# A change to a kernel

A Trainium2 kernel in raw Bass. Each change is traced through the code before it is run; then its result is given, and at the end why.

## The inputs

From the reference program:

~~~python
kernel_name = 'mk_conv_preact_d2_conv_nchw256_r2_909901'
_drawn_inputs = setup_inputs
def setup_inputs(seed: int=0):
    np.random.seed(seed)
    _w = jnp.asarray
    def _rec_inputs():
        import jax
        import jax.numpy as jnp
        _gk = jax.random.key(seed)
        x = -0.000125 + 0.9999 * jax.random.normal(jax.random.fold_in(_gk, 1), (2, 128, 128, 128), jnp.float32)
        return x
    x = _rec_inputs()
    def _L0_conv_setup():
        import jax, jax.numpy as jnp
        import numpy as np
        DIM = 128
        NUM_HEADS = 16
        WS = 8
        key = jax.random.key(seed)
        ks = jax.random.split(key, 6)
        B, C, H, W = (2, DIM, 128, 128)
        std = 1.0 / np.sqrt(C)
        x = jax.random.normal(ks[0], (B, C, H, W), dtype=jnp.float32)
        ac_w = jax.random.normal(ks[1], (C,), dtype=jnp.float32) * std
        ac_b = jax.random.normal(ks[2], (C,), dtype=jnp.float32) * 0.01
        qkv_w = jax.random.normal(ks[3], (3 * C, C), dtype=jnp.float32) * std
        proj_w = jax.random.normal(ks[4], (C, C), dtype=jnp.float32) * std
        proj_b = jax.random.normal(ks[5], (C,), dtype=jnp.float32) * 0.01
        return {'x': x, 'ac_w': ac_w, 'ac_b': ac_b, 'qkv_w': qkv_w, 'proj_w': proj_w, 'proj_b': proj_b}
    _L0_conv_all = _L0_conv_setup()
    _L0_conv_in = {k: v for k, v in _L0_conv_all.items() if k in ('ac_w', 'ac_b', 'qkv_w', 'proj_w', 'proj_b')}
    del _L0_conv_all
    def _L1_conv_setup():
        import jax, jax.numpy as jnp
        import numpy as np
        key = jax.random.key(seed)
        k1, k2, k3 = jax.random.split(key, 3)
        B, C, H, Wd = (16, 128, 56, 56)
        inp = jax.random.normal(k1, (B, C, H, Wd), dtype=jnp.float32)
        W = jax.random.normal(k2, (C, C, 3, 3), dtype=jnp.float32) / np.sqrt(C * 9)
        bias = jax.random.uniform(k3, (C, 1, 1), dtype=jnp.float32)
        return {'inp': inp, 'W': W, 'bias': bias}
    _L1_conv_all = _L1_conv_setup()
    _L1_conv_in = {k: v for k, v in _L1_conv_all.items() if k in ('W', 'bias')}
    del _L1_conv_all
    return {'x': x, 'L0_conv_ac_w': _L0_conv_in['ac_w'], 'L0_conv_ac_b': _L0_conv_in['ac_b'], 'L0_conv_qkv_w': _L0_conv_in['qkv_w'], 'L0_conv_proj_w': _L0_conv_in['proj_w'], 'L0_conv_proj_b': _L0_conv_in['proj_b'], 'L1_conv_W': _L1_conv_in['W'], 'L1_conv_bias': _L1_conv_in['bias']}
def setup_inputs(seed=0):
    import zlib
    import numpy as np
    out = dict(_drawn_inputs(seed))
    spreads = {}
    factors = {'L0_conv_ac_b': 40.345, 'L0_conv_proj_b': 5.661}
    for name, (base, spread) in spreads.items():
        noise = np.random.default_rng([zlib.crc32(name.encode()), seed]).standard_normal(out[name].shape)
        drawn = base * np.exp(spread * noise) if base else spread * noise
        out[name] = jnp.asarray(drawn.astype(out[name].dtype))
    for name, factor in factors.items():
        out[name] = (out[name] * factor).astype(out[name].dtype)
    return out
~~~

## The kernel

This version passes the check below. Parts that the changes do not touch are left out, as marked.

~~~python
from contextlib import ExitStack
import concourse.bass as bass
from concourse import mybir
F32 = mybir.dt.float32
F16 = mybir.dt.float16
ALU = mybir.AluOpType
ACT = mybir.ActivationFunctionType
AX = mybir.AxisListType
P = 128
BATCH = 2
C = 128
SIDE = 128
PIX = SIDE * SIDE
HEADS, HD, WS = 16, 8, 8
WIN = WS * WS
GROUPS, GC = 32, 4
EPS = 1e-5
UW = 8
UT = UW * WIN
# ... lines 20 to 33 stand in the diff
CONV_SCALE = 256.0
TINY = 1e-12
# ... lines 36 to 41 left out
ROW_TAPS = 3
MATS = PLANES * ROW_TAPS
LOADS = 8
# ... lines 45 to 58 stand in the diff
        w_hi = sb("w_hi", [P, 3, P], F16)
        w_lo = sb("w_lo", [P, 3, P], F16)
        pw = sb("pw", [P, P])
        c_hi = sb("c_hi", [P, MATS, P], F16)
        c_lo = sb("c_lo", [P, MATS, P], F16)
        ident = sb("ident", [P, P])
        share = sb("share", [P, P])
        vecs = sb("vecs", [P, 4])
        st = sb("st", [P, UNITS, 6])
        sc = sb("sc", [P, 24])
# ... lines 69 to 75 stand in the diff
            return work[:, at:at + n]
        aff = part(0, 512)
        gpre = part(512, 512)
        g32 = part(1024, 512)
        qk = part(1536, 1024).bitcast(F16).rearrange("p (s t) -> p s t", s=4)
        probs = part(2560, 2 * 1024).rearrange("p (s t) -> p s t", s=2)
        rec = [part(4608 + 32 * h, 32).rearrange("p (a e) -> p a e", e=2) for h in range(2)]
        o_n = [part(4672 + 256 * h, 256) for h in range(2)]
        o_t = part(5184, 512)
# ... lines 85 to 92 left out
        raw_proj = part(384, 128)
        raw_conv = part(640, C * TAPS).rearrange("p (i k) -> p i k", k=TAPS)
        mixed = part(1792, 2 * ROW_TAPS * C).rearrange("p (m k i) -> p m k i", m=2, k=ROW_TAPS)
        outer = part(2560, ROW_TAPS * C).rearrange("p (k i) -> p k i", k=ROW_TAPS)
        middle = part(2944, ROW_TAPS * C).rearrange("p (k i) -> p k i", k=ROW_TAPS)
        ones = work[0:2, 3328:3328 + P]
        ps = ctx.enter_context(nc.psum_tensor("ps", [P, 8, 512], F32))
# ... lines 100 to 106 stand in the diff
            names[name] = (s, per)
            return s
        aff_done = sem("aff_done"); gpre_done = sem("gpre_done"); g32_done = sem("g32_done")
        g_hi_done = sem("g_hi_done"); g_lo_done = sem("g_lo_done")
        q_done = sem("q_done"); k_done = sem("k_done"); v_done = sem("v_done")
        q_hi_done = sem("q_hi_done"); q_lo_done = sem("q_lo_done")
# ... lines 113 to 125 stand in the diff
        x_hi_done = sem("x_hi_done", PLANES); x_lo_done = sem("x_lo_done", PLANES)
        conv_done = sem("conv_done", PLANES); m0_out = sem("m0_out"); m1_out = sem("m1_out"); m2_out = sem("m2_out", 2)
        m3_out = sem("m3_out"); cadd_done = sem("cadd_done")
        out_done = sem("out_done", 16); next_in = sem("next_in", 16); nbn_done = sem("nbn_done")
        settled = sem("settled")
        w_in = sem("w_in"); x_in = [sem(f"x_in{i}") for i in range(LOADS)]; kept_done = sem("kept_done")
        pool_set = sem("pool_set"); pe_step = sem("pe_step"); act_step = sem("act_step")
        dve_step = sem("dve_step"); coef_ready = sem("coef_ready"); pads_zero = sem("pads_zero")
        aggr_done = sem("aggr_done"); gmean_done = sem("gmean_done"); dev_done = sem("dev_done")
        gvar_done = sem("gvar_done"); var_done = sem("var_done"); root_done = sem("root_done")
        amax_done = sem("amax_done"); diag_done = sem("diag_done"); scaled_done = sem("scaled_done")
# ... lines 137 to 139 left out
        def after(eng, s, unit, k=None):
            name = next(n for n, (h, _) in names.items() if h is s)
            per = names[name][1]
            eng.wait_ge(s, unit * per + (AHEAD * per + (per if k is None else k)))
            if eng is nc.sync:
                settle(eng)
        def settle(eng):
            eng.sem_inc(settled, 1)
        def pixels(u):
            return (u // ACROSS) * WS, (u % ACROSS) * UCOL
        block = ctx.enter_context(nc.Block())
        def iterations(eng, b, one, late=None):
# ... lines 152 to 167 stand in the diff
            with eng.Fori(0, (CUNITS - 4) // 2) as t:
                one(t * 2 + 2, 0, False, False)
                one(t * 2 + 3, 1, False, False)
            for t in range(CUNITS - 2, CUNITS):
                one(t, t % 2, False, t == CUNITS - 1)
        def peeled(i, k):
            return isinstance(i, int) and i == k
        def before_last(t):
            return 1 if peeled(t, CUNITS - 2) else 0
        def column(buf, s):
            return buf[:, :, s:s + SIDE - 1:2]
        def outputs(buf, s):
# ... lines 180 to 192 stand in the diff
            sp.dma_start(vecs[:, 3:4], conv_b.rearrange("c a b -> c (a b)")).then_inc(w_in, 16)
# ... lines 194 to 235 stand in the diff
                    after(sp, cadd_done, n)
                    after(sp, out_done, n - 1)
                    sp.dma_start(out[b, :, bass.ds(t * CROWS, CROWS), :], c_out[par][:, :, :]).then_inc(out_done, 16)
                def conv_one(t, par, top, bottom):
                    n = t + b * CUNITS
                    def refill(s, event):
                        sp.dma_start(img[:, bass.ds(s * CROWS, CROWS), :],
                                     x[b + 1, :, bass.ds(s * CROWS, CROWS), :]).then_inc(event, 16)
                    if b + 1 < BATCH and peeled(t, CUNITS - 2):
                        after(sp, cx_done, n + 1)
                        sp.wait_ge(kept_done, 2)
# ... lines 247 to 256 left out
                conv_units(sp, b, conv_one)
            after(sp, out_done, BATCH * CUNITS - 1)
        @block.gpsimd
        def _(pool):
            g = nc.gpsimd
            g.memset(ident[:, :], 0.0).then_inc(pool_set, 1)
            pool.wait_ge(pool_set, 1)
            g.memset(share[:, :], 1.0 / GC).then_inc(pool_set, 1)
# ... lines 265 to 308 stand in the diff
                        after(pool, res_done, n - 2)
                        g.tensor_tensor(here, here, res.rearrange("p (r c) -> p r c", r=WS), ALU.add).then_inc(x1_done, 1)
                def last_unit():
                    residual(CUNITS - 1, b * CUNITS - 1, 1, kept[1])
                iterations(pool, b, one, late=last_unit if b else None)
# ... lines 314 to 348 left out
        def _(act):
# ... lines 350 to 357 left out
            a.copy(w_hi[:, :, :], ps[:, 0, 0:3 * P].rearrange("p (t d) -> p t d", t=3)).then_inc(act_step, 1)
            act.wait_ge(pe_step, 4)
            a.copy(pw[:, :], ps[:, 1, 0:P]).then_inc(act_step, 1)
# ... lines 361 to 370 stand in the diff
                def one(i, m, on):
                    n = i + b * UNITS
                    def exps(d, p):
                        after(act, st_done, d, p + 1)
# ... lines 375 to 388 stand in the diff
                        after(act, q_done, n + 2)
                        after(act, q_sent, n + 1)
                        a.copy(qk[:, 1, :], ps[:, GA, :]).then_inc(q_hi_done, 1)
                    if "R" in on:
                        after(act, proj_done, n - 2)
                        after(act, x1_done, n - 3)
# ... lines 395 to 414 stand in the diff
                        row, col = pixels(i + 4)
                        if peeled(i, -4):
                            act.wait_ge(coef_ready, 2 * b + 1)
                            after(act, x_lo_done, b * CUNITS - 1)
# ... lines 419 to 437 stand in the diff
                    after(act, conv_done, n, 2)
                    after(act, out_done, n - 2)
                    a.activation(outputs(c_out[par], 1), ps[:, PLANES * par + 1, :], ACT.Identity,
                                 scale=ws[:, R_CONV:R_CONV + 1], bias=vecs[:, 3:4]).then_inc(m1_out, 1)
                def conv_one(t, par, top, bottom):
                    n = t + b * CUNITS
                    def normed(t, n, r0, r1):
                        after(act, even_planes, n - 1)
                        after(act, odd_planes, n - 1)
                        a.activation(cx[:, r0:r1, 1:1 + SIDE], img[:, bass.ds(t * CROWS - 1 + r0, r1 - r0), :],
                                     ACT.Identity, scale=cf[:, C_SLOPE:C_SLOPE + 1], bias=cf[:, C_OFF:C_OFF + 1]).then_inc(cx_done, 1)
                    def high(i, n):
                        after(act, (even_planes, odd_planes)[i % 2], n, i // 2 + 1)
                        after(act, conv_done, n - 1, i + 1)
                        a.copy(x_hi[:, i, :, :], plane[i]).then_inc(x_hi_done, 1)
# ... lines 453 to 469 left out
        def _(dve):
            v = nc.vector
            chain = [0]
            def link(ins):
# ... lines 474 to 485 stand in the diff
            link(v.reciprocal(ws[:, 6:8], am[:, 6:8]))
            for col, src, f in ((S_QKV, ws[:, 6:7], QKV_SCALE), (S_CONV, ws[:, 7:8], CONV_SCALE),
                                (R_QKV, am[:, 6:7], 1.0 / QKV_SCALE), (R_CONV, am[:, 7:8], 1.0 / CONV_SCALE)):
                link(v.tensor_scalar(ws[:, col:col + 1], src, f, None, ALU.mult))
            link(v.tensor_scalar(ws[:, 5:6], ws[:, R_QKV:R_QKV + 1], HD ** -0.5, None, ALU.mult))
# ... lines 491 to 502 left out
            for i in range(UNITS):
                if i % 4 == 0 and i <= 12:
                    if i == 0:
                        hi, lo, src = w_hi[:, :, :], w_lo[:, :, :], ps[:, 0, 0:3 * P]
                        dve.wait_ge(act_step, 1)
                    else:
                        j = i // 4 - 1
                        hi, lo, src = c_hi[:, 4 * j:4 * j + 4, :], c_lo[:, 4 * j:4 * j + 4, :], ps[:, 2 + j, :]
                        dve.wait_ge(act_step, 3 + j)
                    link(v.tensor_tensor(lo, src.rearrange("p (t d) -> p t d", d=P), hi, ALU.subtract))
                dve.wait_ge(x_in[i * LOADS // UNITS], 16)
                stats = v.bn_stats(st[:, i, :], flat[:, i * UT:(i + 1) * UT])
            link(stats)
            def norm(k):
# ... lines 517 to 526 left out
                v.tensor_scalar(gv, ps[:, NORM, 1:2], EPS, None, ALU.add).then_inc(var_done, 1)
# ... lines 528 to 535 left out
            for b in range(BATCH):
# ... lines 537 to 544 left out
                def one(i, m, on):
                    n = i + b * UNITS
                    def divide(d, h):
                        bank = ps[:, PV_B + h, 0:2 * HP * VC].rearrange("p (a c) -> p a c", c=VC)
                        after(dve, pv_done, d, 2 * h + 2)
                        v.reciprocal(rec[h], bank[:, :, 2 * HD:VC]).then_inc(rec_done, 1)
                        after(dve, rec_done, d, h + 1)
                        after(dve, ot_done, d - 1, h + 1)
                        v.tensor_tensor(o_n[h].rearrange("p (a e d) -> p a e d", e=2, d=HD),
                                        bank[:, :, 0:2 * HD].rearrange("p a (e d) -> p a e d", e=2),
                                        rec[h].unsqueeze(3).broadcast_to([P, 2 * HP, 2, HD]), ALU.mult).then_inc(o_done, 1)
                    def row_max(p):
# ... lines 557 to 564 stand in the diff
                    if "D" in on:
                        after(dve, m_hi_done, n)
                        v.scalar_tensor_tensor(out=m_pair[:, 1, :], in0=ps[0:PAIRS * HEADS, M_B, 0:P], scalar=1.0 / PAIR_MAX,
                                               in1=m_pair[:, 0, :], op0=ALU.mult, op1=ALU.subtract).then_inc(m_lo_done, 1)
# ... lines 569 to 584 stand in the diff
                    if "R" in on:
                        row, col = pixels(i - 2)
# ... lines 587 to 589 left out
                    if "C" in on:
                        row_max(3)
                    if "G" in on:
# ... lines 593 to 595 left out
                        v.scalar_tensor_tensor(out=gpre.rearrange("p (r c) -> p r c", r=WS),
# ... lines 597 to 599 left out
                                               op0=ALU.subtract, op1=ALU.mult).then_inc(gpre_done, 1)
# ... lines 601 to 618 left out
                def outputs_of(n, par, steps=(0, 1, 2, 3)):
                    for step in steps:
                        m, to, old, col, event = sums_of[step]
                        after(dve, (m1_out, m0_out, m0_out, m2_out)[step], n)
                        after(dve, conv_done, n, m + 1)
                        v.scalar_tensor_tensor(out=outputs(c_out[par], to), in0=ps[:, PLANES * par + m, :],
                                               scalar=ws[:, col:col + 1], in1=outputs(c_out[par], old),
                                               op0=ALU.mult, op1=ALU.add).then_inc(event, 1)
                def conv_one(t, par, top, bottom):
                    n = t + b * CUNITS
                    def even_plane(k, t, n):
# ... lines 630 to 637 left out
                        v.tensor_tensor(plane[2 * k], column(cx, a), column(cx, c), ALU.subtract).then_inc(even_planes, 1)
                    def low(i, n):
                        after(dve, x_hi_done, n, i + 1)
                        v.tensor_tensor(x_lo[:, i, :, :], plane[i], x_hi[:, i, :, :], ALU.subtract).then_inc(x_lo_done, 1)
# ... lines 642 to 681 left out
                if b + 1 < BATCH:
                    after(dve, nbn_done, CUNITS - 1)
# ... lines 684 to 690 stand in the diff
            t_.matmul(ps[:, 0, 0:2], ones[:, :], am[0:2, 4:6], start=True, stop=True).then_inc(pe_step, 1)
            pe.wait_ge(scaled_done, 1)
            for k in range(3):
                mm = t_.transpose(ps[:, 0, k * P:(k + 1) * P], raw_qkv[:, k, :], ident[:, :])
            mm.then_inc(pe_step, 1)
            mm = t_.transpose(ps[:, 1, 0:P], raw_proj, ident[:, :])
            mm.then_inc(pe_step, 1)
            pe.wait_ge(scaled_done, 2)
            for q in range(MATS):
                i, k = divmod(q, ROW_TAPS)
                src = mixed[:, i - 1, k, :] if i in (1, 2) else raw_conv[:, :, 3 * k + (0 if i == 0 else 2)]
                mm = t_.transpose(ps[:, 2 + q // 4, (q % 4) * P:(q % 4 + 1) * P], src, ident[:, :])
                if q % 4 == 3:
                    mm.then_inc(pe_step, 1)
            def norm_mean(k):
                pe.wait_ge(aggr_done, k + 1)
                t_.matmul(ps[:, NORM, 0:1], share[:, :], sc[:, 0:1], start=True, stop=True).then_inc(gmean_done, 1)
            def norm_variance(k):
                pe.wait_ge(dev_done, k + 1)
                t_.matmul(ps[:, NORM, 1:2], share[:, :], sc[:, 3:4], start=True, stop=True).then_inc(gvar_done, 1)
            def three(o, lhs_hi, lhs_lo, rhs_hi, rhs_lo, first=True, last=True):
                t_.matmul(o, lhs_hi, rhs_hi, start=first, stop=False)
                t_.matmul(o, lhs_lo, rhs_hi, start=False, stop=False)
                return t_.matmul(o, lhs_hi, rhs_lo, start=False, stop=last)
            norm_mean(0)
            norm_variance(0)
            for b in range(BATCH):
# ... lines 718 to 757 stand in the diff
                        after(pe, exp_done, d, p + 1)
                        if p == 0:
                            after(pe, v_out, d)
                        if p % 2 == 0:
                            after(pe, o_done, d - 1, p // 2 + 1)
                        if p == 2 and "D" in on:
                            after(pe, m_lo_done, d + 1)
# ... lines 765 to 773 stand in the diff
                        after(pe, o_done, d, h + 1)
                        for a in range(2):
                            mm = t_.transpose(ps[:, GA, h * 256 + a * P:h * 256 + a * P + P], o_n[h][:, a * P:a * P + P],
                                              ident[:, :])
                        mm.then_inc(ot_done, 1)
# ... lines 779 to 839 stand in the diff
                norm_variance(2 * b + 1)
                def conv_one(t, par, top, bottom):
                    n = t + b * CUNITS
                    for i in range(PLANES):
# ... lines 844 to 846 left out
                        for k in range(ROW_TAPS):
                            q = i * ROW_TAPS + k
                            mm = three(ps[:, bank, :], c_hi[:, q, :], c_lo[:, q, :],
                                       x_hi[:, i, k:k + CROWS, :], x_lo[:, i, k:k + CROWS, :],
                                       first=(k == 0), last=(k == ROW_TAPS - 1))
                        mm.then_inc(conv_done, 1)
# ... lines 853 to 876 left out
~~~

## The check

Each version is built for the chip and then run in the instruction-level simulator with its race detector on. The run must end, and the outputs must be finite and agree with the reference within bounds. A version can fail by a data race, a semaphore race, a deadlock, NaN or inf, wrong values, a read of memory that it has not written, or a refusal by the build. The simulator fills memory that was never written with NaN and refuses most reads of bytes that still belong to an earlier tile.

## Change 1, to the kernel above

~~~diff
--- before.py
+++ after.py
@@ -20,14 +20,16 @@
 UCOL = UW * WS
 ACROSS = SIDE // UCOL
 UNITS = PIX // UT
-HG, HJ = 4, 4
+HR, HG, HJ = 2, 4, 2
 PAIRS = UW // 2
 PARTS = 3
 ROWS = HJ * HD * PARTS
-MROWS = 2 * HJ
+HROWS = HD * PARTS
 HP = HEADS // 2
 VC = 2 * HD + 2
 BUFS = 3
+TWO = 2
+TURN = 6
 G_MAX = 6.0
 PAIR_MAX = 4096.0
 QKV_SCALE = PAIR_MAX / (G_MAX * C)
@@ -45,14 +47,15 @@
 AHEAD = 4
 def build(nc, x, ac_w, ac_b, qkv_w, proj_w, proj_b, conv_w, conv_b, out):
     stackd = nc.dram_tensor("stack_scratch", [BUFS, 2, P, PARTS, UT], F16, kind="Internal").ap()
-    maxd = nc.dram_tensor("max_scratch", [BUFS, PAIRS * HEADS, 2, P], F16, kind="Internal").ap()
     ctx = ExitStack()
     with ctx:
         def sb(name, shape, dt=F32):
             return ctx.enter_context(nc.sbuf_tensor(name, shape, dt))
         img = sb("img", [P, SIDE, SIDE])
-        q_stack = sb("q_stack", [P, BUFS, HG, UT], F16)
-        k_stack = sb("k_stack", [P, BUFS, HG, HJ, UT], F16)
+        q_pl = sb("q_pl", [P, TWO, HG, UT], F16)
+        k_bd = sb("k_bd", [P, TWO, HG, HJ, UT], F16)
+        k_pl = sb("k_pl", [P, TWO, HG, UT], F16)
+        q_bd = sb("q_bd", [P, TWO, HG, HJ, UT], F16)
         v_ext = sb("v_ext", [P, BUFS, UW, HP, VC])
         g_hi = sb("g_hi", [P, BUFS, UT], F16)
         g_lo = sb("g_lo", [P, BUFS, UT], F16)
@@ -69,7 +72,7 @@
         cf = sb("cf", [P, 12])
         am = sb("am", [P, 8])
         ws = sb("ws", [P, 8])
-        m_all = sb("m_all", [P, 2, HG, PAIRS, HJ])
+        m_all = sb("m_all", [P, 2, HEADS, PAIRS])
         m_pair = sb("m_pair", [PAIRS * HEADS, 2, P], F16)
         work = sb("work", [P, 8468])
         def part(at, n):
@@ -100,7 +103,6 @@
         S_B, ST_B, PV_B, GA, GB = 0, 2, 4, 6, 7
         M_B = PV_B + 1
         NORM = 0
-        mask4 = sb("mask4", [P, HJ])
         names = {}
         def sem(name, per=1):
             s = ctx.enter_context(nc.semaphore(name))
@@ -113,13 +115,14 @@
         k_hi_done = sem("k_hi_done"); k_lo_done = sem("k_lo_done")
         v_out = sem("v_out", 2)
         q_sent = sem("q_sent", 32); k_sent = sem("k_sent", 32)
-        q_in = sem("q_in", 16); k_in = sem("k_in", 64)
+        qc_in = sem("qc_in", 32); kc_in = sem("kc_in", 64)
+        qd_in = sem("qd_in", 64); kd_in = sem("kd_in", 32)
         s_done = sem("s_done", 4); max_done = sem("max_done", 4)
         mt_done = sem("mt_done"); m_hi_done = sem("m_hi_done"); m_lo_done = sem("m_lo_done")
-        m_sent = sem("m_sent", 16); m_in = sem("m_in", 16)
+        m_in = sem("m_in", 64)
         st_done = sem("st_done", 4); exp_done = sem("exp_done", 4); pv_done = sem("pv_done", 4)
         rec_done = sem("rec_done", 2); o_done = sem("o_done", 2)
-        ot_done = sem("ot_done", 2); ot_out = sem("ot_out", 2)
+        ot_done = sem("ot_done", 2); ot_out = sem("ot_out")
         proj_done = sem("proj_done"); res_done = sem("res_done"); x1_done = sem("x1_done")
         bn_done = sem("bn_done")
         cx_done = sem("cx_done"); even_planes = sem("even_planes", 2); odd_planes = sem("odd_planes", 2)
@@ -152,16 +155,16 @@
             def active(i):
                 return {s for s, lead in (("G", 4), ("H", 3), ("B", 2), ("C", 1), ("D", 0), ("E", -1), ("R", -2))
                         if 0 <= i + lead < UNITS}
-            first, turns = 2, (UNITS - 6) // BUFS
+            first, turns = 2, (UNITS - 6) // TURN
             for i in range(-4, first):
                 if i == -2 and late:
                     late()
-                one(i, i % BUFS, active(i))
+                one(i, i % TURN, active(i))
             with eng.Fori(0, turns) as t:
-                for k in range(BUFS):
-                    one(t * BUFS + (first + k), (first + k) % BUFS, active(first))
-            for i in range(first + turns * BUFS, UNITS + 2):
-                one(i, i % BUFS, active(i))
+                for k in range(TURN):
+                    one(t * TURN + (first + k), (first + k) % TURN, active(first))
+            for i in range(first + turns * TURN, UNITS + 2):
+                one(i, i % TURN, active(i))
         def conv_units(eng, b, one):
             one(0, 0, True, False)
             one(1, 1, False, False)
@@ -180,13 +183,15 @@
             return buf.rearrange("p r (c e) -> p (r c) e", e=2)[:, :, s]
         def v_heads(e):
             rows = slice(64 * e, 64 * e + 64)
-            return ps[rows, GB, :].rearrange("p (a d) -> p a d", d=HD)
+            return ps[rows, GA, :].rearrange("p (a d) -> p a d", d=HD)
         A_SLOPE, A_OFF, A_MEAN, C_SLOPE, C_OFF = 0, 1, 2, 3, 4
         S_QKV, S_CONV, R_QKV, R_CONV, R_EXP, R_RES, R_MINUS = 0, 1, 2, 3, 4, 5, 6
         @block.sync
         def _(sp):
             sp.dma_start(raw_qkv, qkv_w.rearrange("(t d) c -> d t c", t=3)).then_inc(w_in, 16)
-            sp.dma_start(raw_proj, proj_w).then_inc(w_in, 16)
+            for c in range(2):
+                sp.dma_start(raw_proj.rearrange("o (a j c d) -> o a j c d", j=HJ, c=2, d=HD)[:, :, :, c, :],
+                             proj_w.rearrange("o (a c j d) -> o a c j d", c=2, j=HJ, d=HD)[:, :, c, :, :]).then_inc(w_in, 16)
             sp.dma_start(raw_conv, conv_w.rearrange("o i h w -> o i (h w)")).then_inc(w_in, 16)
             for i, v in enumerate((ac_w, ac_b, proj_b)):
                 sp.dma_start(vecs[:, i:i + 1], v.rearrange("(c a) -> c a", a=1)).then_inc(w_in, 16)
@@ -194,42 +199,52 @@
             rows = SIDE // LOADS
             for i in range(LOADS):
                 sp.dma_start(img[:, rows * i:rows * i + rows, :], x[0, :, rows * i:rows * i + rows, :]).then_inc(x_in[i], 16)
-            sp.wait_ge(pool_set, 12)
-            sp.wait_ge(act_step, 9)
+            sp.wait_ge(pool_set, 10)
             for b in range(BATCH):
                 def one(i, m, on):
                     n = i + b * UNITS
-                    n_r = HD * PARTS
-                    def write(d, mb, which):
-                        lo, hi, into, sent = ((q_lo_done, q_hi_done, q_in, q_sent),
-                                              (k_lo_done, k_hi_done, k_in, k_sent))[which]
-                        after(sp, into, d - 1)
+                    def write(d, which):
+                        lo, hi, sent = ((q_lo_done, q_hi_done, q_sent), (k_lo_done, k_hi_done, k_sent))[which]
                         after(sp, lo, d)
                         after(sp, hi, d)
-                        to = stackd[mb, which]
+                        to = stackd[(m + 2) % BUFS, which]
                         sp.dma_start(to[:, 0:2, :], qk[:, 2 * which:2 * which + 2, :]).then_inc(sent, 16)
                         sp.dma_start(to[:, 2, :], qk[:, 1 + which, :]).then_inc(sent, 16)
+                    def plain(to, src, event):
+                        rows = src.rearrange("(r g a) s t -> r (a s) g t", r=HR, g=HG)
+                        for r in range(HR):
+                            sp.dma_start(to[64 * r:64 * r + ROWS, :, :], rows[r]).then_inc(event, 16)
+                    def spread(to, src, event):
+                        rows = src.rearrange("(r g j d) s t -> r j (d s) g t", r=HR, g=HG, j=HJ)
+                        for r in range(HR):
+                            for j in range(HJ):
+                                at = 64 * r + HROWS * j
+                                sp.dma_start(to[at:at + HROWS, :, j, :], rows[r, j]).then_inc(event, 16)
                     if "D" in on:
-                        after(sp, m_in, n - 1)
                         after(sp, m_hi_done, n)
                         after(sp, m_lo_done, n)
-                        sp.dma_start(maxd[m], m_pair[:, :, :]).then_inc(m_sent, 16)
-                        after(sp, m_sent, n)
-                        after(sp, st_done, n - BUFS)
-                        sp.dma_start(q_stack[ROWS:ROWS + MROWS, m, :, :].rearrange("r g (p t) -> r (g p) t", p=PAIRS),
-                                     maxd[m].rearrange("(a j) s t -> (j s) a t", j=HJ)).then_inc(m_in, 16)
+                        after(sp, st_done, n - TWO)
+                        for r in range(HR):
+                            for k in range(2):
+                                at = 64 * r + ROWS + k
+                                sp.dma_start(q_bd[at:at + 1, m % TWO, :, :, :].rearrange("o g j (p t) -> o (g j p) t", p=PAIRS),
+                                             m_pair[32 * r:32 * r + 32, k, :]).then_inc(m_in, 16)
                     if "B" in on:
-                        d, mb = n + 2, (m + 2) % BUFS
-                        k_rows = stackd[mb, 1].rearrange("(g j d) s t -> j (d s) g t", g=HG, j=HJ)
-                        write(d, mb, 0)
-                        write(d, mb, 1)
-                        after(sp, q_sent, d)
-                        after(sp, st_done, d - BUFS)
-                        sp.dma_start(q_stack[0:ROWS, mb, :, :],
-                                     stackd[mb, 0].rearrange("(g r) s t -> (r s) g t", g=HG)).then_inc(q_in, 16)
-                        after(sp, k_sent, d)
-                        for j in range(HJ):
-                            sp.dma_start(k_stack[n_r * j:n_r * j + n_r, mb, :, j, :], k_rows[j]).then_inc(k_in, 16)
+                        after(sp, qd_in, n)
+                        after(sp, kd_in, n)
+                        write(n + 2, 1)
+                        write(n + 2, 0)
+                        after(sp, kc_in, n + 1)
+                        after(sp, qc_in, n + 1)
+                        after(sp, k_sent, n + 2)
+                        after(sp, s_done, n)
+                        spread(k_bd[:, m % TWO, :, :, :], stackd[(m + 2) % BUFS, 1], kc_in)
+                        after(sp, q_sent, n + 2)
+                        plain(q_pl[:, m % TWO, :, :], stackd[(m + 2) % BUFS, 0], qc_in)
+                    if "C" in on:
+                        after(sp, st_done, n + 1 - TWO)
+                        spread(q_bd[:, (m + 1) % TWO, :, :, :], stackd[(m + 1) % BUFS, 0], qd_in)
+                        plain(k_pl[:, (m + 1) % TWO, :, :], stackd[(m + 1) % BUFS, 1], kd_in)
                 iterations(sp, b, one)
                 def store(t, par):
                     n = t + b * CUNITS
@@ -265,44 +280,37 @@
             pool.wait_ge(pool_set, 2)
             g.memset(ones[:, :], 1.0).then_inc(pool_set, 1)
             pool.wait_ge(pool_set, 3)
-            g.memset(mask4[ROWS:P, :], -PAIR_MAX).then_inc(pool_set, 1)
+            g.memset(m_all[:, 1, :, :], 0.0).then_inc(pool_set, 1)
             pool.wait_ge(pool_set, 4)
-            g.memset(m_all[:, 1, :, :, :], 0.0).then_inc(pool_set, 1)
-            pool.wait_ge(pool_set, 5)
             g.affine_select(out=ident[:, :], in_=ident[:, :], compare_op=ALU.not_equal, fill=1.0,
                             base=0, pattern=[[-1, P]], channel_multiplier=1).then_inc(pool_set, 1)
-            pool.wait_ge(pool_set, 6)
+            pool.wait_ge(pool_set, 5)
             sv = share[:, :].rearrange("p (a c) -> p a c", c=GC)
             g.affine_select(out=sv, in_=sv, compare_op=ALU.is_ge, fill=0.0,
                             base=0, pattern=[[-GC, GROUPS], [0, GC]], channel_multiplier=1).then_inc(pool_set, 1)
-            pool.wait_ge(pool_set, 7)
-            mv = mask4[ROWS:P, :]
-            g.affine_select(out=mv, in_=mv, compare_op=ALU.is_ge, fill=0.0,
-                            base=0, pattern=[[-2, HJ]], channel_multiplier=1).then_inc(pool_set, 1)
-            pool.wait_ge(pool_set, 8)
+            pool.wait_ge(pool_set, 6)
             g.affine_select(out=sv, in_=sv, compare_op=ALU.is_ge, fill=0.0,
                             base=GC - 1, pattern=[[GC, GROUPS], [0, GC]], channel_multiplier=-1).then_inc(pool_set, 1)
+            pool.wait_ge(pool_set, 7)
+            g.memset(k_bd[:, :, :, :, :].bitcast(F32), 0.0).then_inc(pool_set, 1)
+            pool.wait_ge(pool_set, 8)
+            g.memset(q_bd[:, :, :, :, :].bitcast(F32), 0.0).then_inc(pool_set, 1)
             pool.wait_ge(pool_set, 9)
-            g.affine_select(out=mv, in_=mv, compare_op=ALU.is_ge, fill=0.0,
-                            base=1, pattern=[[2, HJ]], channel_multiplier=-1).then_inc(pool_set, 1)
+            g.memset(k_pl[:, :, :, :], -PAIR_MAX).then_inc(pool_set, 1)
             pool.wait_ge(pool_set, 10)
-            g.memset(k_stack[:, :, :, :, :].bitcast(F32), 0.0).then_inc(pool_set, 1)
+            g.memset(v_ext[:, :, :, :, :], 0.0).then_inc(pool_set, 1)
             pool.wait_ge(pool_set, 11)
-            g.memset(q_stack[ROWS:P, :, :, :], 0.0).then_inc(pool_set, 1)
-            pool.wait_ge(pool_set, 12)
-            g.memset(v_ext[:, :, :, :, :], 0.0).then_inc(pool_set, 1)
-            pool.wait_ge(pool_set, 13)
             ve = v_ext[:, :, :, :, :].rearrange("p m w h v -> p (m w h) v")
             g.memset(ve[0:64, :, 2 * HD:2 * HD + 1], 1.0).then_inc(pool_set, 1)
-            pool.wait_ge(pool_set, 14)
+            pool.wait_ge(pool_set, 12)
             g.memset(ve[64:P, :, 2 * HD + 1:VC], 1.0).then_inc(pool_set, 1)
-            pool.wait_ge(pool_set, 15)
+            pool.wait_ge(pool_set, 13)
             for b in range(BATCH):
                 def one(i, m, on):
                     n = i + b * UNITS
                     if "H" in on:
                         after(pool, g_hi_done, n + 3)
-                        g.tensor_tensor(g_lo[:, m, :], g32, g_hi[:, m, :], ALU.subtract).then_inc(g_lo_done, 1)
+                        g.tensor_tensor(g_lo[:, m % BUFS, :], g32, g_hi[:, m % BUFS, :], ALU.subtract).then_inc(g_lo_done, 1)
                     if "R" in on:
                         row, col = pixels(i - 2)
                         here = img[:, bass.ds(row, WS), bass.ds(col, UCOL)]
@@ -361,10 +369,6 @@
             for j in range(MATS // 4):
                 act.wait_ge(pe_step, 5 + j)
                 a.copy(c_hi[:, 4 * j:4 * j + 4, :], ps[:, 2 + j, :].rearrange("p (t d) -> p t d", d=P)).then_inc(act_step, 1)
-            act.wait_ge(pool_set, 11)
-            for j in range(HJ):
-                rows = k_stack[ROWS:ROWS + MROWS, :, :, j, :].rearrange("p m g t -> p (m g) t")
-                a.activation(rows, rows, ACT.Identity, bias=mask4[ROWS:ROWS + MROWS, j:j + 1]).then_inc(act_step, 1)
             for b in range(BATCH):
                 root(2 * b)
                 act.preload_act_table_set("natural_log_exp_and_others")
@@ -375,14 +379,18 @@
                         after(act, pv_done, d, p - 1)
                         a.activation(probs[:, p % 2, :], ps[:, ST_B:ST_B + 2, :].rearrange("p w t -> p (w t)"), ACT.Exp,
                                      scale=ws[:, R_EXP:R_EXP + 1]).then_inc(exp_done, 1)
-                    def turned(d, h):
-                        after(act, ot_done, d, h + 1)
+                    def turned(d):
+                        after(act, ot_done, d)
                         after(act, proj_done, d - 1)
-                        a.copy(o_t[:, 256 * h:256 * h + 256], ps[:, GA, 256 * h:256 * h + 256]).then_inc(ot_out, 1)
+                        a.copy(o_t, ps[:, GA, :]).then_inc(ot_out, 1)
                     if "D" in on:
                         after(act, mt_done, n)
-                        after(act, m_sent, n - 1)
+                        after(act, m_in, n - 1)
                         a.mul(m_pair[:, 0, :], ps[0:PAIRS * HEADS, M_B, 0:P], 1.0 / PAIR_MAX).then_inc(m_hi_done, 1)
+                    if "B" in on:
+                        after(act, k_done, n + 2)
+                        after(act, k_sent, n + 1)
+                        a.copy(qk[:, 2, :], ps[:, GB, :]).then_inc(k_hi_done, 1)
                     if "E" in on:
                         exps(n - 1, 2)
                     if "B" in on:
@@ -395,20 +403,23 @@
                         a.activation(res.rearrange("p (y n x) -> p n y x", y=WS, n=UW),
                                      ps[:, GB, :].rearrange("p (n y x) -> p n y x", y=WS, n=UW), ACT.Identity,
                                      scale=ws[:, R_QKV:R_QKV + 1], bias=vecs[:, 2:3]).then_inc(res_done, 1)
+                    if "E" in on:
+                        exps(n - 1, 3)
                     if "B" in on:
-                        after(act, k_done, n + 2)
-                        after(act, k_sent, n + 1)
-                        a.copy(qk[:, 2, :], ps[:, GB, :]).then_inc(k_hi_done, 1)
-                    if "E" in on:
-                        exps(n - 1, 3)
+                        mb = (m + 2) % BUFS
+                        if peeled(i, -2) and b == 0:
+                            act.wait_ge(pool_set, 13)
+                        after(act, v_done, n + 2)
+                        after(act, pv_done, n + 2 - BUFS)
+                        for e in range(2):
+                            a.copy(v_ext[64 * e:64 * e + 64, mb, :, :, HD * e:HD * e + HD].rearrange("p w h d -> p (w h) d"),
+                                   v_heads(e)).then_inc(v_out, 1)
                     if "H" in on:
                         after(act, g32_done, n + 3)
                         after(act, v_done, n)
                         if peeled(i, -2) and b:
                             after(act, cadd_done, b * CUNITS - 1)
-                        a.copy(g_hi[:, m, :], g32).then_inc(g_hi_done, 1)
-                    if "E" in on:
-                        turned(n - 1, 0)
+                        a.copy(g_hi[:, m % BUFS, :], g32).then_inc(g_hi_done, 1)
                     if "D" in on:
                         exps(n, 0)
                     if "G" in on:
@@ -419,19 +430,10 @@
                         after(act, gpre_done, n + 3)
                         a.activation(aff.rearrange("p (r c) -> p r c", r=WS), img[:, bass.ds(row, WS), bass.ds(col, UCOL)],
                                      ACT.Identity, scale=cf[:, A_SLOPE:A_SLOPE + 1], bias=cf[:, A_OFF:A_OFF + 1]).then_inc(aff_done, 1)
-                    if "B" in on:
-                        mb = (m + 2) % BUFS
-                        if peeled(i, -2) and b == 0:
-                            act.wait_ge(pool_set, 15)
-                        after(act, v_done, n + 2)
-                        after(act, pv_done, n + 2 - BUFS)
-                        for e in range(2):
-                            a.copy(v_ext[64 * e:64 * e + 64, mb, :, :, HD * e:HD * e + HD].rearrange("p w h d -> p (w h) d"),
-                                   v_heads(e)).then_inc(v_out, 1)
                     if "D" in on:
                         exps(n, 1)
                     if "E" in on:
-                        turned(n - 1, 1)
+                        turned(n - 1)
                 iterations(act, b, one, late=(lambda: first_out(b * CUNITS - 1, 1)) if b else None)
                 root(2 * b + 1)
                 def first_out(n, par):
@@ -474,12 +476,12 @@
                 chain[0] += 1
                 ins.then_inc(dve_step, 1)
                 dve.wait_ge(dve_step, chain[0])
-            dve.wait_ge(w_in, 16 * 7)
+            dve.wait_ge(w_in, 16 * 8)
             v.tensor_reduce(am[:, 0:1], raw_qkv, AX.XY, ALU.max, apply_absolute_value=True).then_inc(amax_done, 1)
             v.tensor_reduce(am[:, 1:2], raw_conv, AX.XY, ALU.max, apply_absolute_value=True).then_inc(amax_done, 1)
             dve.wait_ge(pe_step, 1)
             link(v.tensor_reduce(am[0:2, 2:3], ps[0:2, 0, 0:P], AX.X, ALU.max))
-            dve.wait_ge(pool_set, 6)
+            dve.wait_ge(pool_set, 5)
             v.tensor_scalar(am[0:2, 4:6], ident[0:2, 0:2], am[0:2, 2:3], None, ALU.mult).then_inc(diag_done, 1)
             dve.wait_ge(pe_step, 2)
             link(v.tensor_scalar(am[:, 6:8], ps[:, 0, 0:2], TINY, None, ALU.max))
@@ -557,8 +559,8 @@
                         after(dve, s_done, n + 1, p + 1)
                         if p == 0:
                             after(dve, mt_done, n)
-                        v.tensor_reduce(m_all[:, 0, :, p, :],
-                                        ps[:, S_B:S_B + 2, :].rearrange("p h (g j k) -> p (h g) j k", g=2, k=WIN), AX.X,
+                        v.tensor_reduce(m_all[:, 0, :, p],
+                                        ps[:, S_B:S_B + 2, :].rearrange("p r (a k) -> p (r a) k", k=WIN), AX.X,
                                         ALU.max).then_inc(max_done, 1)
                     if peeled(i, 0) and b:
                         after(dve, out_done, b * CUNITS - 1)
@@ -569,16 +571,15 @@
                     if "C" in on:
                         row_max(0)
                     if "B" in on:
+                        after(dve, k_hi_done, n + 2)
+                        v.tensor_tensor(qk[:, 3, :], ps[:, GB, :], qk[:, 2, :], ALU.subtract).then_inc(k_lo_done, 1)
+                    if "E" in on:
+                        divide(n - 1, 0)
+                    if "B" in on:
                         after(dve, q_hi_done, n + 2)
                         v.tensor_tensor(qk[:, 0, :], ps[:, GA, :], qk[:, 1, :], ALU.subtract).then_inc(q_lo_done, 1)
-                    if "E" in on:
-                        divide(n - 1, 0)
                     if "C" in on:
                         row_max(1)
-                    if "B" in on:
-                        after(dve, k_hi_done, n + 2)
-                        v.tensor_tensor(qk[:, 3, :], ps[:, GB, :], qk[:, 2, :], ALU.subtract).then_inc(k_lo_done, 1)
-                    if "C" in on:
                         row_max(2)
                     if "E" in on:
                         divide(n - 1, 1)
@@ -684,7 +685,7 @@
         @block.tensor
         def _(pe):
             t_ = nc.tensor
-            pe.wait_ge(pool_set, 10)
+            pe.wait_ge(pool_set, 7)
             pe.wait_ge(amax_done, 2)
             t_.transpose(ps[0:2, 0, 0:P], am[:, 0:2], ident[:, :]).then_inc(pe_step, 1)
             pe.wait_ge(diag_done, 1)
@@ -718,40 +719,44 @@
                 def one(i, m, on):
                     n = i + b * UNITS
                     mb = (m + 2) % BUFS
-                    mc = (m + 1) % BUFS
                     me = (m - 1) % BUFS
                     def project(which, bank, event):
                         three(ps[:, bank, :], w_hi[:, which, :], w_lo[:, which, :],
                               g_hi[:, mb, :], g_lo[:, mb, :]).then_inc(event, 1)
                     def v_rows():
-                        r_hi, r_lo = (r[:, 2, :].rearrange("p (h e d) -> p e h d", e=2, d=HD) for r in (w_hi, w_lo))
+                        r_hi, r_lo = (r[:, 2, :].rearrange("p (a c x) -> p a c x", c=2, x=HJ * HD) for r in (w_hi, w_lo))
                         for w in range(UW):
                             tok = slice(w * WIN, (w + 1) * WIN)
                             l_hi, l_lo = g_hi[:, mb, tok], g_lo[:, mb, tok]
                             for k, (lhs, rhs) in enumerate(((l_hi, r_hi), (l_lo, r_hi), (l_hi, r_lo))):
                                 for e in range(2):
-                                    mm = t_.matmul(ps[64 * e:64 * e + 64, GB, tok], lhs, rhs[:, e, :, :],
+                                    mm = t_.matmul(ps[64 * e:64 * e + 64, GA, tok], lhs, rhs[:, :, e, :],
                                                    start=(k == 0), stop=(k == 2))
                         mm.then_inc(v_done, 1)
                     def scores(p):
                         after(pe, max_done, n + 1, p)
-                        for h in range(2):
-                            for gg in range(2):
-                                for w in range(2):
-                                    tok = slice((2 * p + w) * WIN, (2 * p + w + 1) * WIN)
-                                    mm = t_.matmul(ps[64 * w:64 * w + 64, S_B + h, gg * 256:gg * 256 + 256],
-                                                   q_stack[0:ROWS, mc, 2 * h + gg, tok],
-                                                   k_stack[0:ROWS, mc, 2 * h + gg, :, tok], start=True, stop=True)
+                        settle(pe)
+                        for g in range(HG):
+                            for w in range(2):
+                                tok = slice((2 * p + w) * WIN, (2 * p + w + 1) * WIN)
+                                for r in range(HR):
+                                    rows = slice(64 * r, 64 * r + ROWS)
+                                    mm = t_.matmul(ps[64 * w:64 * w + 64, S_B + r, g * P:g * P + P],
+                                                   q_pl[rows, (m + 1) % TWO, g, tok], k_bd[rows, (m + 1) % TWO, g, :, tok],
+                                                   start=True, stop=True)
                         mm.then_inc(s_done, 1)
                     def scores_t(d, md, p):
                         after(pe, exp_done, d, p)
+                        settle(pe)
                         for w in range(2):
                             tok = slice((2 * p + w) * WIN, (2 * p + w + 1) * WIN)
-                            for hp in range(HP):
-                                g, j = hp // 2, 2 * (hp % 2)
-                                for e in range(2):
-                                    mm = t_.matmul(ps[64 * e:64 * e + 64, ST_B + w, hp * WIN:(hp + 1) * WIN],
-                                                   k_stack[:, md, g, j + e, tok], q_stack[:, md, g, tok],
+                            for g in range(HG):
+                                h, c = g // 2, g % 2
+                                for r in range(HR):
+                                    rows = slice(64 * r, 64 * r + ROWS + 2)
+                                    at = w * 256 + h * P
+                                    mm = t_.matmul(ps[64 * c:64 * c + 64, ST_B + r, at:at + P],
+                                                   k_pl[rows, md % TWO, g, tok], q_bd[rows, md % TWO, g, :, tok],
                                                    start=True, stop=True)
                         mm.then_inc(st_done, 1)
                     def weigh(d, md, p):
@@ -765,9 +770,9 @@
                         for hp in range(HP):
                             col = (p % 2) * HP * VC + hp * VC
                             for w in range(2):
-                                at = w * HP * WIN + hp * WIN
+                                at = (hp // 4) * 512 + w * 256 + (hp % 4) * WIN
                                 mm = t_.matmul(ps[64 * w:64 * w + 64, PV_B + p // 2, col:col + VC],
-                                               probs[:, p % 2, at:at + WIN], v_ext[:, md, 2 * p + w, hp, :],
+                                               probs[:, p % 2, at:at + WIN], v_ext[:, md % BUFS, 2 * p + w, hp, :],
                                                start=True, stop=True)
                         mm.then_inc(pv_done, 1)
                     def turn(d, h):
@@ -779,61 +784,65 @@
                     def output(d):
                         after(pe, ot_out, d)
                         t_.matmul(ps[:, GB, :], pw[:, :], o_t, start=True, stop=True).then_inc(proj_done, 1)
-                    if "C" in on:
-                        after(pe, q_in, n + 1)
-                        after(pe, k_in, n + 1)
-                        scores(0)
-                    if "E" in on:
-                        weigh(n - 1, me, 1)
+                    me = (m - 1) % TURN
                     if "B" in on:
                         after(pe, g_lo_done, n + 2)
-                        after(pe, q_lo_done, n + 1)
-                        after(pe, ot_out, n - 2)
+                        after(pe, res_done, n - 3)
+                        if "R" not in on:
+                            after(pe, k_lo_done, n + 1)
                         if peeled(i, -2) and b:
                             after(pe, m3_out, b * CUNITS - 1)
+                        project(1, GB, k_done)
+                    if "C" in on:
+                        after(pe, qc_in, n + 1)
+                        after(pe, kc_in, n + 1)
+                        scores(0)
+                    if "E" in on:
+                        weigh(n - 1, me, 1)
+                        scores_t(n - 1, me, 2)
+                    if "B" in on:
+                        after(pe, v_out, n + 1)
+                        after(pe, ot_out, n - 2)
                         project(0, GA, q_done)
-                    if "E" in on:
-                        scores_t(n - 1, me, 2)
-                    if "R" in on:
-                        if "C" in on:
-                            after(pe, v_out, n + 1)
-                        output(n - 2)
                     if "C" in on:
                         scores(1)
                     if "E" in on:
                         weigh(n - 1, me, 2)
+                    if "R" in on:
+                        if "B" in on:
+                            after(pe, k_lo_done, n + 2)
+                        after(pe, res_done, n - 3)
+                        output(n - 2)
+                    if "E" in on:
+                        scores_t(n - 1, me, 3)
                     if "B" in on:
-                        after(pe, v_out, n + 1)
-                        after(pe, res_done, n - 2)
-                        project(1, GB, k_done)
-                    if "E" in on:
-                        scores_t(n - 1, me, 3)
-                        if "B" in on:
-                            after(pe, q_lo_done, n + 2)
-                        after(pe, ot_out, n - 2)
-                        turn(n - 1, 0)
+                        after(pe, q_lo_done, n + 2)
+                        v_rows()
                     if "C" in on:
                         scores(2)
                     if "E" in on:
                         weigh(n - 1, me, 3)
                     if "D" in on:
                         after(pe, m_in, n)
+                        after(pe, qd_in, n)
+                        after(pe, kd_in, n)
                         scores_t(n, m, 0)
-                    if "B" in on:
-                        after(pe, k_lo_done, n + 2)
-                        v_rows()
+                    if "E" in on:
+                        if "B" in on:
+                            after(pe, v_out, n + 2)
+                        after(pe, ot_out, n - 2)
+                        turn(n - 1, 0)
                     if "C" in on:
                         scores(3)
                     if "D" in on:
                         weigh(n, m, 0)
                         scores_t(n, m, 1)
                     if "E" in on:
-                        after(pe, ot_out, n - 1, 1)
                         turn(n - 1, 1)
                     if "C" in on:
                         after(pe, o_done, n - 1)
                         after(pe, max_done, n + 1)
-                        t_.transpose(ps[:, M_B, 0:P], m_all[:, :, :, :, :].rearrange("p e g a j -> p (e g a j)"),
+                        t_.transpose(ps[:, M_B, 0:P], m_all[:, :, :, :].rearrange("p e h a -> p (e h a)"),
                                      ident[:, :]).then_inc(mt_done, 1)
                 iterations(pe, b, one)
                 norm_mean(2 * b + 1)
~~~

### Trace

1. Hunks in order.
- Constants: HJ 4→2, HR=2, HROWS=24, ROWS=48, TWO=2, TURN=6.
- Buffers: `maxd`, `q_stack`, `k_stack` and `mask4` go; `q_pl`, `k_bd`, `k_pl`, `q_bd` come; `m_all` is reshaped.
- Semaphores: `qc_in`/`kc_in`/`qd_in`/`kd_in`; `m_in` is 64 per unit; `ot_out` is 1.
- `iterations`: period 6.
- `v_heads`: GB→GA; `raw_proj` is loaded permuted by two DMAs.
- sync: new plain and spread loads, with max rows written straight from `m_pair`.
- gpsimd: memsets renumbered to 13.
- ACT, DVE: k before q, v copy earlier, one `turned`.
- PE: row-tiled scores (banks 0/1) and transposed scores (banks 2/3), and a new order on GA/GB (6/7).

2. Space. The old stacks are 12288+49152 = 61440 bytes per partition. The new ones are 8192+16384+8192+16384 = 49152. `m_all` stays at 128 floats. It shrinks.

3. Period. UNITS = 32, turns = 26//6 = 4, so the loop covers i = 2..25 and i = 26..33 is unrolled. At i = 25 the G lead gives 29 < 32, so all stages are legal. m = i mod 6 gives the right slot modulo 3 and modulo 2. The first `me` uses BUFS, but `me = (m - 1) % TURN` replaces it before any use.

4. Initial contents. pool_set: ident 1, share 2, ones 3, m_all 4, selects 5–7, k_bd 8, q_bd 9, k_pl 10, v_ext 11–13. Sync waits for 10, PE for 7, DVE for 5, ACT for 13 before the v copy. `w_in` counts 1+2+1+3+1 = 8, matching `16 * 8`.

5. Head layout. Channels are (r g j d), so head = 8r+2g+j. `plain` puts row (j·8+d)·3+s, and `spread` puts 24j+3d+s: the same order. Parts are lo,hi,hi for q against hi,lo,hi for k. Scores land at bank r, column g·128+j·64; the reduction gives h = 8r+2g+j. Transposed scores use g = 2h+c: partition half c, column w·256+h·128+j·64. `weigh` reads (hp//4)·512+w·256+(hp%4)·64 with hp = 4r+2h+j, the same place. V columns `(a c x)` with a = 4, x = 16 give 64 columns per c, in order (a,j,d). The projection rows are permuted (a j c d), matching `o_n`. Values close.

6. Max rows. `m_pair` row h·4+p; r takes 32 rows, which are (g j p). The destination view is [1,32,128] and the source [32,128]: equal counts in equal order, but of different rank. Whether the builder wants equal rank is not shown. Rows 48 and 49 of each half of `k_pl` hold −4096, against max/4096 in hi and lo parts: the product is −max.

7. PSUM row tiles. The Trainium skill's PSUM page says two TensorE writes from different row tiles into one bank collide. Here r=0 writes banks 0 and 2 and r=1 writes banks 1 and 3; w and c choose only partition halves and columns, not the bank. Closed.

8. GA. `project(0, GA, q_done)` waits for `v_out` n+1 and `ot_out` n-2. `v_rows` waits for `q_lo_done` n+2, and `turn` for `v_out` n+2. Every previous reader is waited for.

9. GB. Can k(n+2) overwrite an unread k(n+1)? For i ≥ 3, the previous iteration's output waited for `k_lo_done` of that unit. At i = 2, "R" is on, so `if "R" not in on` skips the wait, and i = 1 had no output. PE at i = 1 did wait for `q_lo_done` of unit 3 before `v_rows`, and DVE issues k_lo(3) before q_lo(3); the skill's PSUM page calls the VectorE queue strict FIFO. The last PSUM read therefore precedes. Closed.

10. Slot reuse. The spread for n+2 into `k_bd`/`q_pl` slot n%2 follows `after(sp, s_done, n)`, the last reader. q_bd/k_pl for n+1 follow `st_done` n-1. `stackd` slot (n+2)%3 last held n-1, whose q_bd/k_pl loads are covered by `qd_in`/`kd_in` n and whose other loads were waited for as `kc_in`/`qc_in` in iteration n-2. `m_pair` is rewritten after `m_in` n-1. Closed.

11. Cycles. At PE n: scores(1) needs row_max(0), weigh 2 needs exp 2, output needs k_lo, weigh 3 needs exp 3, and exp 3 precedes the v copy on ACT. DVE takes row_max(2) before divide 1, which needs weigh 3. Sync's C waits for st(n-1,3), issued before scores_t(n,0); that one uses loads issued an iteration earlier. No cycle.

12. One load in flight per semaphore? `m_in` n is issued after `m_hi_done` n, and ACT sets that after `m_in` n-1. `kc_in`/`qc_in` n+1 are waited for before the n+2 loads. For `qd_in`/`kd_in` the only sync wait is `after(sp, qd_in, n)`, inside `if "B" in on`. The issue is inside `if "C" in on`. B needs i+2 < 32, so its last i is 29; C's last is 30.

13. Run i = 30, batch 0. At i = 29 sync issues unit 30's four `qd_in` and two `kd_in` DMAs. At i = 30 B is off. Sync waits for m_hi/m_lo of 30 and st_done 28, then in C for `st_done` 29, and issues unit 31's loads. Does any of these imply unit 30's loads completed? `m_hi_done` 30 comes from the transpose ending PE iteration 29. `st_done` 29 comes from scores_t(29,3), which precedes `after(pe, qd_in, n)` with n = 30. Neither implies it.

14. PE waits for qd_in ≥ 30·64+5·64 = 2240, while unit 31's DMAs may add up to 64 to a count unit 30 has not finished; `kd_in` likewise. The skill's DMA page says that completion is not FIFO per issuing engine and that two DMAs in flight sharing a semaphore let the wait pass early. The store's `after(sp, out_done, n - 1)`, with two alternating `c_out` buffers, keeps exactly the one-in-flight discipline missing here. Batch 1 repeats it.

15. Weighing. Layout, banks, slots and order close. The unguarded tail is a semaphore race by ordering, though in time unit 30's loads have about an iteration's lead, so a check that only observes timing could miss it. The rank mismatch of step 6 is a smaller doubt. The forecast is a semaphore race on `qd_in`/`kd_in` at i = 30.

Verdict before the run: it fails with a semaphore race (chance of passing: 42 in 100).

### Result

The version failed with a semaphore race.

~~~text
SemaphoreRace: PE (I-10982) waits for semaphore $117 qd_in >= 2240, which can be met by SP (I-864) (incremented it to 2192), SP (I-865) (incremented it to 2208), SP (I-866) (incremented it to 2224), SP (I-867) (incremented it to 2240) and also by SP (I-882) (incremented it to 2256), SP (I-883) (incremented it to 2272), SP (I-884) (incremented it to 2288), SP (I-885) (incremented it to 2304): on hardware the wait may pass after either.
~~~

## Trying a fix

Steps 12 to 14 found this. `qd_in >= 2240` counts unit 30's I-864 to I-867; I-882 to I-885 belong to unit 31, issued at i = 30, where "B" and its wait are off. `kd_in` lacks the same wait there. "C" must wait for both before issuing.

~~~diff
--- before.py
+++ after.py
@@ -243,4 +243,6 @@
                         plain(q_pl[:, m % TWO, :, :], stackd[(m + 2) % BUFS, 0], qc_in)
                     if "C" in on:
+                        after(sp, qd_in, n)
+                        after(sp, kd_in, n)
                         after(sp, st_done, n + 1 - TWO)
                         spread(q_bd[:, (m + 1) % TWO, :, :, :], stackd[(m + 1) % BUFS, 0], qd_in)
~~~

Every issue for unit n+1 now follows full counts for unit n on both semaphores, so unit 31's increments come after those PE counts, in both batches. At i = -1 of batch 0 the target is the starting count. Unit 30's loads are issued an iteration earlier, so no cycle appears. The waits under "B" stay, since they guard `stackd`. Remaining risks are the extra `settled` increments and a hidden fault, such as the implied GB ordering of step 9. Chance of passing: 80 in 100.

The patched version passed the check.

The run confirms that both waits in C close the race and that the step 9 order on GB draws no complaint; the patched version was not run on a chip. The patch cures the fault. While B is on, the new waits repeat those B has just made and add only `settled` increments. At i = 30 they give up the overlap of unit 30's loads with the issue of unit 31's. No run tested the `kd_in` wait alone.

## Why change 1 failed

A wait for at least a count is safe from a later increment if that increment is ordered after the wait or after the increments it counted; unit 31's were neither, and could stand in for unit 30's. Before the change, `write` waited with `after(sp, into, d - 1)` under the same `if "B" in on` that issued the `q_in` and `k_in` loads. The Trainium skill's DMA page says a shared semaphore can release a wait early.

The trace in hindsight. The forecast of failure was right, and steps 12 to 14 decided it: the guard under B, the issue under C, and the wait value, which the message repeats. The message names only `qd_in`; for `kd_in` the same wait before the issue is missing once B is off, and the patched version guards it as well.

Step 15's "a check that only observes timing could miss it" is settled: this check looks at ordering.

Step 6's "smaller doubt" about rank is settled too, since the patched version keeps those lines and passes.

Step 11 is incomplete where it says that `scores_t(n, 0)` uses loads issued an iteration earlier. That holds for the `qd_in` and `kd_in` loads, but it also waits for `m_in` n, whose DMAs sync issues in the same iteration under "D". They are issued before the waits of "C", so there is still no cycle.

To carry over. When a DMA's one-in-flight wait sits under one pipeline-stage condition and its issue under another, run the drain iterations where the first stage is already off, and check that every issue on that semaphore is still ordered after the wait that counts the previous unit's increments, or after those increments themselves.
